# A change to a kernel

A Trainium2 kernel in Tile. Each change is traced through the code before it is run; then its result is given, and at the end why.

## The inputs

From the reference program:

~~~python
kernel_name = 'mk_pixart_resid_d2_seqx_r8_7837e1'
~~~

The reference program's inputs, by name, type and shape:

~~~text
x: float32 [16, 128, 128]
cond_1024: float32 [16, 128]
ctx_1024: float32 [16, 77, 128]
L0_xcond_attn1_wq: float32 [128, 1024]
L0_xcond_attn1_wk: float32 [128, 1024]
L0_xcond_attn1_wv: float32 [128, 1024]
L0_xcond_attn1_wo: float32 [1024, 128]
L0_xcond_attn1_bo: float32 [128]
L0_xcond_attn2_wq: float32 [128, 1024]
L0_xcond_attn2_wk: float32 [128, 1024]
L0_xcond_attn2_wv: float32 [128, 1024]
L0_xcond_attn2_wo: float32 [1024, 128]
L0_xcond_attn2_bo: float32 [128]
L0_xcond_ff_w1: float32 [128, 1024]
L0_xcond_ff_b1: float32 [1024]
L0_xcond_ff_w2: float32 [512, 128]
L0_xcond_ff_b2: float32 [128]
L0_xcond_norm1_w: float32 [128, 256]
L0_xcond_norm1_b: float32 [256]
L0_xcond_norm2_w: float32 [128, 256]
L0_xcond_norm2_b: float32 [256]
L0_xcond_norm3_w: float32 [128, 256]
L0_xcond_norm3_b: float32 [256]
L0_ffn_sg: float32 [352, 128]
L0_ffn_su: float32 [352, 128]
L0_ffn_sd: float32 [128, 352]
L0_ffn_rg: float32 [7, 352, 128]
L0_ffn_ru: float32 [7, 352, 128]
L0_ffn_rd: float32 [7, 128, 352]
L0_ffn_wr: float32 [7, 128]
L0_ffn_rb: float32 [7]
L1_xcond_q_mu: float32 [1, 1, 128]
L1_xcond_q_logsig: float32 [1, 1, 128]
L1_xcond_lnkv_g: float32 [128]
L1_xcond_lnkv_b: float32 [128]
L1_xcond_lnq_g: float32 [128]
L1_xcond_lnq_b: float32 [128]
L1_xcond_lnm_g: float32 [128]
L1_xcond_lnm_b: float32 [128]
L1_xcond_lnp_g: float32 [128]
L1_xcond_lnp_b: float32 [128]
L1_xcond_wk: float32 [128, 128]
L1_xcond_bk: float32 [128]
L1_xcond_wv: float32 [128, 128]
L1_xcond_bv: float32 [128]
L1_xcond_wq: float32 [128, 128]
L1_xcond_bq: float32 [128]
L1_xcond_wu: float32 [128, 128]
L1_xcond_bu: float32 [128]
L1_xcond_w1: float32 [128, 128]
L1_xcond_b1: float32 [128]
L1_xcond_w2: float32 [128, 128]
L1_xcond_b2: float32 [128]
L1_ffn_w_gate: float32 [128, 8]
L1_ffn_b_gate: float32 [8]
L1_ffn_W1: float32 [8, 128, 512]
L1_ffn_b1: float32 [8, 512]
L1_ffn_W2: float32 [8, 512, 128]
L1_ffn_b2: float32 [8, 128]
~~~

## The kernel

This version passes the check below. Parts that the changes do not touch are left out, as marked.

~~~python
import math
from contextlib import ExitStack
import concourse.bass as bass
import concourse.tile as tile
from concourse import mybir
from concourse._compat import with_exitstack
from concourse.ap import dram_disjoint_views
from concourse.masks import make_identity
F32 = mybir.dt.float32
I32 = mybir.dt.int32
AF = mybir.ActivationFunctionType
ALU = mybir.AluOpType
AX = mybir.AxisListType
PSUM = bass.MemoryType.PSUM
P = 128
B = 16
D = 128
NC = 77
H = 16
DH = 64
EX0 = 8
I0 = 352
EX1 = 8
M1 = 512
# ... lines 25 to 31 stand in the diff
    return (pairs + ne * (P - 1)) // P
C_NORM = 0
C_FFB1 = 6
C_LNKV, C_LNQ, C_LNM = 14, 16, 18
C_BK, C_BV, C_BQ, C_B1S = 20, 21, 22, 23
N_COLS = 24
(R_BO1, R_BO2, R_FFB2, R_QMU, R_QLS, R_LNPG, R_LNPB, R_BU, R_B2S) = range(9)
R_COND = 9
# ... lines 40 to 42 left out
def pixart_kernel(
    ctx: ExitStack,
# ... lines 45 to 50 left out
    rows: bass.AP,
    norm_w: bass.AP,
    attn_w: bass.AP,
    glu_w: bass.AP,
    moe0_w: bass.AP,
    slot_w: bass.AP,
    moe1_w: bass.AP,
    gate_w: bass.AP,
    out: bass.AP,
):
    nc = tc.nc
    V, S, G, PE = nc.vector, nc.scalar, nc.gpsimd, nc.tensor
    const = ctx.enter_context(tc.tile_pool(name="const", bufs=1))
# ... lines 64 to 107 stand in the diff
    def scratch(nm, nt):
        z = dram.tile([nt * P, D], F32, name=f"sorted_z{nm}")
        y = dram.tile([nt * P, D], F32, name=f"sorted_y{nm}")
        for j in range(0, nt, 4):
            n = min(4, nt - j)
            dma(out=z[j * P : (j + n) * P, :].rearrange("(k p) d -> p k d", p=P), in_=zero_sb[:, :n, :])
        return z, y
    ident = const.tile([P, P], F32, name="ident")
    make_identity(nc, ident)
    def col(i, p=P):
        return cols_sb[:p, i : i + 1]
# ... lines 119 to 125 stand in the diff
        V.tensor_scalar(ada_sh[:, k, :], pe[:, 1, :], col(C_NORM + 2 * k + 1), None, ALU.add)
    mhalf = const.tile([P, 4], F32, name="mhalf")
    G.memset(mhalf, -0.5)
    def small(nm, tag, p, n, lane):
        return sm.tile([P, 4], F32, name=f"{tag}{nm}", tag=f"{tag}{lane}", bufs=6 if lane == "" else 2)[:p, :n]
    def rsqrt(v, p, n, nm, lane):
        y = small(nm, "y", p, n, lane)
        G.tensor_tensor(y, v, mhalf[:p, :n], ALU.pow)
        return y
    def ln_stats(src, p, n, nm, lane=""):
        st = sm.tile([P, 4, 6], F32, name=f"st{nm}", tag=f"st{lane}", bufs=6 if lane == "" else 2)[:p, :n, :]
        for i in range(n):
            V.bn_stats(st[:, i, :], src[:, i, :])
        me, qe, mo, qo = (st[:, :, k] for k in (1, 2, 4, 5))
        dm, mean, q = (small(nm, k, p, n, lane) for k in ("dm", "mv", "qq"))
        V.tensor_tensor(dm, me, mo, ALU.subtract)
        V.scalar_tensor_tensor(q, qe, D * LN_EPS, qo, ALU.add, ALU.add)
        V.scalar_tensor_tensor(dm, dm, 0.25, dm, ALU.mult, ALU.mult)
        V.scalar_tensor_tensor(q, q, 1.0 / D, dm, ALU.mult, ALU.add)
        rs = rsqrt(q, p, n, nm, lane)
        V.tensor_tensor(mean, me, mo, ALU.add)
        V.tensor_scalar(mean, mean, 0.5, None, ALU.mult)
        return rs, mean
    def normalize(dst, src, rs, mean, n):
        for i in range(n):
# ... lines 151 to 158 stand in the diff
        normalize(dst, src, rs, mean, k)
        for i in range(k, n):
# ... lines 161 to 168 stand in the diff
    def row_add(ap, k, n):
# ... lines 170 to 277 stand in the diff
            V.tensor_scalar(
# ... lines 279 to 287 stand in the diff
            for c in range(n):
                PE.matmul(
# ... lines 290 to 339 stand in the diff
                ps[j] = wide(f"glu{g}_{c}_{j}")
# ... lines 341 to 349 stand in the diff
        m = small(nm, "m", P, 4, lane)
        V.tensor_reduce(m, lg, AX.X, ALU.max)
        V.tensor_tensor(oh, lg, m.unsqueeze(2).to_broadcast([P, 4, ne]), ALU.is_equal)
        desc = srow[:, 23 - ne : 23].unsqueeze(1).to_broadcast([P, 4, ne])
        V.tensor_tensor(oh, oh, desc, ALU.mult)
        f = small(nm, "f", P, 4, lane)
        V.tensor_reduce(f, oh, AX.X, ALU.max)
# ... lines 357 to 368 stand in the diff
        out=before, in_=before, compare_op=ALU.is_gt, fill=0.0, base=0, pattern=[[1, P]], channel_multiplier=-1
    )
    ones = rt.tile([P, P], F32, name="ones")
    G.memset(ones, 1.0)
    NTM = n_tiles(2 * PARTS[0][1] * P, EX0 - 1)
    tile0 = rt.tile([P, NTM], F32, name="tile0")
    G.iota(tile0, pattern=[[P, NTM]], base=0, channel_multiplier=0, allow_small_or_imprecise_dtypes=True)
    w_issue = []
    class Routed:
        def __init__(self, kind, part, ne, nk, w, w0):
            self.nm = nm = f"{kind}{part}_"
            self.part, self.ne, self.nk, self.w, self.w0 = part, ne, nk, w, w0
            self.b0, self.nb = PARTS[part]
# ... lines 382 to 388 stand in the diff
            self.wk = self.tile([P, nk, nb], "wk")
            V.memset(self.any[:, nb, :], 0.0)
            V.memset(self.cum[:, 0, :], 0.0)
        def tile(self, shape, tag, dt=F32):
            return rt.tile(shape, dt, name=f"{tag}{self.nm}", tag=f"{tag}{self.part}")
        def group(self, i):
            return slice(4 * i, 4 * i + 4)
        def normed(self, i, nm):
            g = self.b0 // 4 + i
            rg = r[:, 4 * g : 4 * g + 4, :]
# ... lines 399 to 405 stand in the diff
        def count(self, i):
            for b in range(4 * i, 4 * i + 4):
# ... lines 408 to 414 stand in the diff
            V.tensor_scalar(ci, pr[:, nb, :], float(P - 1), None, ALU.add)
            V.tensor_scalar(ci, ci, 7, 7, ALU.logical_shift_right, ALU.logical_shift_left)
            sc = [rt.tile([P, 16], F32, name=f"sc{nm}{k}", tag=f"sc{k}") for k in range(4)]
            for t in sc:
                V.memset(t[:, :8], 0.0)
            V.tensor_copy(sc[0][:, 8 : 8 + ne], ci)
            for k in range(3):
                V.tensor_tensor(
                    sc[k + 1][:, 8 : 8 + ne], sc[k][:, 8 : 8 + ne], sc[k][:, 8 - (1 << k) : 8 + ne - (1 << k)], ALU.add
                )
            ends, starts = sc[3][:, 8 : 8 + ne], sc[3][:, 7 : 7 + ne]
            past = rt.tile([P, NTM, 8], F32, name=f"past{nm}", tag="past")[:1, :nt, :ne]
            V.tensor_tensor(
                past, tile0[:1, :nt].unsqueeze(2).to_broadcast([1, nt, ne]),
                ends[:1].unsqueeze(1).to_broadcast([1, nt, ne]), ALU.is_ge,
            )
            te = rt.tile([1, NTM], F32, name=f"te{nm}", tag="te")[:, :nt]
# ... lines 432 to 435 left out
            at = rt.tile([P, nb, ne], F32, name=f"at{nm}", tag="at")
# ... lines 437 to 440 left out
            self.slot = self.tile([P, nk * nb], "slot", I32)
            V.tensor_copy(self.slot, sl.rearrange("p k b -> p (k b)"))
            self.ws = []
        def weights(self):
# ... lines 445 to 448 left out
            with tc.issue_after(w_issue[-1]) if w_issue else ExitStack():
# ... lines 450 to 452 left out
                w_issue.append(dma(out=w[:, : self.w.shape[1]], in_=self.w[bass.ds(row, P), :]).ins)
            self.ws.append(w)
        def scatter(self):
            for _ in range(WBUFS - 1):
                self.weights()
            nb = self.nb
            views = dram_disjoint_views(self.sz, self.nk * nb)
            for n in range(self.nk * nb):
                G.indirect_dma_start(
                    out=views[n], out_offset=bass.IndirectOffsetOnAxis(ap=self.slot[:, n : n + 1], axis=0),
                    in_=self.z[:, n % nb, :], in_offset=None,
                )
        def tiles(self, up, down):
            nt, zs, zT, acts = self.nt, {}, {}, {}
# ... lines 467 to 473 stand in the diff
                    )
                PE.transpose(t, zs[0][:, j % 4, :], ident)
                zT[j] = ph.tile([P, P], F32, name=f"zTn{self.nm}{j}", tag="zTn", bufs=3)
                S.copy(zT[j], t)
            def finish(j):
                y = psX.tile([P, D], F32, name=f"yn{self.nm}{j}", tag="x")
                ys = ph.tile([P, D], F32, name=f"ys{self.nm}{j}", tag="ysn", bufs=4)
                down(self.ws[j], acts[j], y, ys)
                self.weights()
                nc.scalar.dma_start(out=self.sy[j * P : (j + 1) * P, :], in_=ys)
            turn(0, psX.tile([P, P], F32, name=f"tn{self.nm}", tag="x"))
# ... lines 485 to 494 left out
        def combine(self, i):
            for b in range(4 * i, 4 * i + 4):
                for k in range(self.nk):
                    yb = ph.tile([P, D], F32, name=f"yg{self.nm}{b}_{k}", tag="ygn", bufs=4)
                    n = k * self.nb + b
                    G.indirect_dma_start(
                        out=yb, out_offset=None, in_=self.sy,
                        in_offset=bass.IndirectOffsetOnAxis(ap=self.slot[:, n : n + 1], axis=0),
                    )
                    rb = r[:, self.b0 + b, :]
                    V.scalar_tensor_tensor(rb, yb, self.wk[:, k, b : b + 1], rb, ALU.mult, ALU.add)
    def moe0_route(R, i):
        nm, gs, g = f"{R.nm}{i}", R.group(i), R.b0 // 4 + i
        zT = R.normed(i, nm)
        ne = EX0 - 1
        lg = router(g, zT, 0, ne, 0, nm)
        m1 = one_hot_max(lg, ne, f"a{nm}", R.oh[:, 0, gs, :], g)
# ... lines 512 to 518 left out
        V.tensor_tensor(th, m1, m2, ALU.subtract)
        S.activation(th, th, AF.Tanh, scale=0.5)
        V.tensor_scalar(R.wk[:, 0, gs], th, 0.5, 0.5, ALU.mult, ALU.add)
        V.tensor_scalar(R.wk[:, 1, gs], th, -0.5, 0.5, ALU.mult, ALU.add)
        return zT
    def silu_gate(a, gate, up, nm, n):
        th = ph.tile([P, 512], F32, name=f"th{nm}", tag="gate")[:, :n]
        S.activation(th, gate, AF.Tanh, scale=0.5)
        gs = ph.tile([P, 512], F32, name=f"gs{nm}", tag="gate2")[:, :n]
        V.scalar_tensor_tensor(gs, th, 1.0, gate, ALU.add, ALU.mult)
# ... lines 529 to 543 stand in the diff
        ps = []
        for j in range(2):
            ps.append(wide(f"gu{nm}_{j}"))
            for c in range(3):
                k = j * IP + c * P
# ... lines 549 to 555 stand in the diff
        for c in range(3):
            PE.matmul(
                y, lhsT=a[:, c * P : (c + 1) * P], rhs=w[:, 2 * IP + c * D : 2 * IP + (c + 1) * D],
                start=(c == 0), stop=(c == 2),
            )
        S.copy(ys, y)
# ... lines 562 to 588 stand in the diff
            vu[:, b0 : b0 + 4, 0:D], pu[:NC], brow[:NC, R_BU, :].unsqueeze(1).to_broadcast([NC, 4, D]), ALU.add
# ... lines 590 to 598 stand in the diff
        rs, mean = ln_stats(rg, P, 4, f"n{g}", g)
        normalize(sl, rg, rs, mean, 4)
        V.tensor_tensor(sl, sl, eqs.unsqueeze(1).to_broadcast([P, 4, D]), ALU.mult)
# ... lines 602 to 628 stand in the diff
                pl[:, i, :], lhsT=skT[:, b * NC : (b + 1) * NC], rhs=qT[:, i * P : (i + 1) * P], start=True, stop=True
            )
        mx = small(nm, "smx", NC, 4, g)
        V.tensor_reduce(mx, pl, AX.X, ALU.max)
        e = work(g, f"se{nm}", [P, 4, P])[:NC]
        V.tensor_tensor(e, pl, mx.unsqueeze(2).to_broadcast([NC, 4, P]), ALU.subtract)
        S.activation(e, e, AF.Exp, scale=SC)
        ri = small(nm, "sri", NC, 4, g)
        V.tensor_reduce(ri, e, AX.X, ALU.add)
        V.reciprocal(ri, ri)
        for i in range(4):
            G.tensor_scalar(e[:, i, :], e[:, i, :], ri[:, i : i + 1], 1e-8, ALU.mult, ALU.add)
        return e
# ... lines 642 to 648 stand in the diff
            ri = small(f"{nm}_{h}", "sru", P, 2, g)
            V.reciprocal(ri, pu[:, :, D])
            for i in range(2):
                sl = slots[:, b0 + 2 * h + i, :]
                V.scalar_tensor_tensor(sl, pu[:, i, 0:D], ri[:, i : i + 1], sl, ALU.mult, ALU.add)
    def slot_mlp_in(it, g):
        return slot_norm_t(g, f"m{it}_{g}", C_LNM)
# ... lines 656 to 672 stand in the diff
        rs, mean = ln_stats(sl, P, 4, f"p{it}_{g}", g)
        normalize_on(sl, sl, rs, mean, 4, 0, f"p{it}_{g}", g)
        for k, op in ((R_LNPG, ALU.mult), (R_LNPB, ALU.add)):
            V.tensor_tensor(sl, sl, brow[:, k, :].unsqueeze(1).to_broadcast([P, 4, D]), op)
    def moe1_route(R, i):
        nm, gs, g = f"{R.nm}{i}", R.group(i), R.b0 // 4 + i
        zT = R.normed(i, nm)
        lg = router(g, zT, 7, EX1, 7, nm)
        m = one_hot_max(lg, EX1, nm, R.oh[:, 0, gs, :], g)
        V.tensor_copy(R.any[:, gs, :], R.oh[:, 0, gs, :])
        R.count(i)
        ex = sm.tile([P, 4, 8], F32, name=f"ex{nm}", tag=f"lg2{g}", bufs=1)
        V.tensor_tensor(ex, lg, m.unsqueeze(2).to_broadcast([P, 4, EX1]), ALU.subtract)
        S.activation(ex, ex, AF.Exp)
        pm = R.wk[:, 0, gs]
        V.tensor_reduce(pm, ex, AX.X, ALU.add)
        V.reciprocal(pm, pm)
    def moe1_up(w, zT, nm):
        acts = []
        for j in range(2):
            ps = wide(f"h1{nm}_{j}")
            spare = ps[:, 3 * P :]
# ... lines 695 to 701 stand in the diff
                    S.activation(a[:, c, :], src, AF.Relu, bias=w[:, b1 : b1 + 1])
                else:
                    V.tensor_scalar(a[:, c, :], src, w[:, b1 : b1 + 1], 0.0, ALU.add, ALU.max)
                acts.append(a[:, c, :])
            if j == 0:
                yield spare
        yield acts
    def moe1_down(w, a, y, ys):
# ... lines 710 to 716 stand in the diff
        gs = range(b0 // 4, (b0 + nb) // 4)
        for g in gs:
            slot_init(g)
        for it in range(T_SLOTS):
            qs = {g: slot_query(it, g) for g in gs}
            es = {g: slot_attend(it, g, qs[g]) for g in gs}
            hs = {}
            for g in gs:
                slot_update(it, g, es[g])
                hs[g] = slot_mlp_in(it, g)
            for g in gs:
                slot_mlp(it, g, hs[g])
            for g in gs:
                slot_close(it, g)
# ... lines 731 to 740 stand in the diff
        R.scatter()
        return z
# ... lines 743 to 765 stand in the diff
    for p in range(2):
        for i in range(PARTS[p][1] // 4):
            m1[p].combine(i)
            b0 = PARTS[p][0] + 4 * i
            dma(out=outr[:, b0 : b0 + 4, :], in_=r[:, b0 : b0 + 4, :])
def _layout(a):
    import numpy as np
    cat = np.concatenate
    def chunks(w):
        return cat(np.split(w, w.shape[0] // P, axis=0), axis=1)
# ... lines 776 to 782 left out
    rows = cat(
# ... lines 784 to 800 left out
        for w1, w2, b1, b2 in zip(*[a["L1_ffn_" + n] for n in ("W1", "W2", "b1", "b2")])
# ... lines 802 to 817 left out
def kernel(**inputs):
# ... lines 819 to 825 left out
    for name, v in _layout({k: _np.asarray(v) for k, v in inputs.items()}).items():
        v = _np.ascontiguousarray(v)
        arrays[f"in_{name}_dram"] = v
        args.append(nc.dram_tensor(f"in_{name}_dram", v.shape, _mybir.dt.from_np(v.dtype), kind="ExternalInput").ap())
    args.append(nc.dram_tensor("out_0_dram", (B, P, D), _mybir.dt.float32, kind="ExternalOutput").ap())
# ... lines 831 to 834 left out
~~~

## The check

Each version is built for the chip and then run in the instruction-level simulator with its race detector on. The run must end, and the outputs must be finite and agree with the reference within bounds. A version can fail by a data race, a semaphore race, a deadlock, NaN or inf, wrong values, a read of memory that it has not written, or a refusal by the build. The simulator fills memory that was never written with NaN and refuses most reads of bytes that still belong to an earlier tile. Tile gives a tile its slot at its first write; tiles of one tag take their slots in the order in which the code first writes them, while other ready work may be reordered; a deadlock over slots is found when the kernel is built.

## Change 1, to the kernel above

~~~diff
--- before.py
+++ after.py
@@ -25,7 +25,7 @@
 T_SLOTS = 3
 LN_EPS = 1e-5
 PARTS = ((0, 12), (12, 4))
-WBUFS = 6
+WBUFS = 4
 WT = 1156
 IP = 384
 def n_tiles(pairs, ne):
@@ -64,44 +64,59 @@
     sm = ctx.enter_context(tc.tile_pool(name="sm", bufs=6))
     zp = ctx.enter_context(tc.tile_pool(name="zp", bufs=2))
     att_ctx = ExitStack()
-    psS = att_ctx.enter_context(tc.tile_pool(name="psS", bufs=2, space=PSUM))
-    psT = att_ctx.enter_context(tc.tile_pool(name="psT", bufs=2, space=PSUM))
-    psM = att_ctx.enter_context(tc.tile_pool(name="psM", bufs=2, space=PSUM))
-    x0 = const.tile([P, B, D], F32, name="x0")
     r = const.tile([P, B, D], F32, name="r")
     cols_sb = const.tile([P, N_COLS], F32, name="cols_sb")
     condT = const.tile([P, B], F32, name="condT")
-    attc = att_ctx.enter_context(tc.tile_pool(name="attc", bufs=1))
-    normw = attc.tile([P, 6, D], F32, name="normw")
-    ctxT = attc.tile([P, B * NC], F32, name="ctxT")
     brow = const.tile([P, 9, D], F32, name="brow")
     srow = const.tile([P, 23], F32, name="srow")
     gluw = const.tile([P, 12, D], F32, name="gluw")
     slotw = const.tile([P, 6, D], F32, name="slotw")
     gatew = const.tile([P, 15], F32, name="gatew")
     wsh = const.tile([P, 3 * IP], F32, name="wsh")
+    ccond = const.tile([B, D], F32, name="ccond")
     xr = x.rearrange("b s d -> s b d")
     dma = nc.sync.dma_start
-    wpool = att_ctx.enter_context(tc.tile_pool(name="w", bufs=4))
-    def load_w(src, n, name):
-        t = wpool.tile([P, n], F32, name=name, tag="w")
-        dma(out=t, in_=src)
-        return t
-    dma(out=x0[:, 0:2, :], in_=xr[:, 0:2, :])
+    class Attention:
+        def __init__(self, part, es, ring):
+            self.part, self.ring = part, ring
+            self.b0, self.nb = PARTS[part]
+            self.sb = es.enter_context(tc.tile_pool(name=f"att{part}", bufs=ring, reuse_waits="tile"))
+            px, tag = (self.sb, "x0") if part == 0 else (zp, "x")
+            self.x = px.tile([P, self.nb, D], F32, name=f"x{part}", tag=tag, bufs=part + 1)
+            self.ctxT = self.sb.tile([P, self.nb * NC], F32, name=f"ctxT{part}", bufs=1)
+            self.w = []
+        def load_x(self, b, n):
+            b0 = self.b0 + b
+            dma(out=self.x[:, b : b + n, :], in_=xr[:, b0 : b0 + n, :])
+        def load_ctx(self):
+            dma(out=self.ctxT, in_=ctx_feat[:, self.b0 * NC : (self.b0 + self.nb) * NC])
+        def load_w(self, k):
+            t = self.sb.tile([P, 2048], F32, name=f"wa{self.part}_{k}", tag=f"w{k % 2}")
+            dma(out=t, in_=attn_w[k])
+            self.w.append(t)
+    att = Attention(0, att_ctx, 2)
+    normw = att.sb.tile([P, 6, D], F32, name="normw", bufs=1)
+    att.load_x(0, 2)
     dma(out=cols_sb, in_=cols)
     dma(out=condT, in_=cond_t)
     dma(out=normw, in_=norm_w.rearrange("p (k d) -> p k d", d=D))
-    w_att = [load_w(attn_w[0], 2048, "wa0"), load_w(attn_w[1], 2048, "wa1")]
+    att.load_w(0)
+    att.load_w(1)
     dma(out=brow, in_=rows[0, 0 : 9 * D].partition_broadcast(P).rearrange("p (k d) -> p k d", d=D))
     dma(out=srow, in_=rows[0, R_SMALL * D : N_ROWS].partition_broadcast(P))
-    for b in range(2, B, 2):
-        dma(out=x0[:, b : b + 2, :], in_=xr[:, b : b + 2, :])
-    dma(out=ctxT, in_=ctx_feat)
-    w_att += [load_w(attn_w[2], 2048, "wa2"), load_w(attn_w[3], 2048, "wa3")]
+    for b in range(2, PARTS[0][1], 2):
+        att.load_x(b, 2)
+    att.load_ctx()
+    att.load_w(2)
+    att.load_w(3)
     dma(out=gluw, in_=glu_w.rearrange("p (k d) -> p k d", d=D))
     dma(out=gatew, in_=gate_w)
     dma(out=wsh, in_=moe0_w[0:P, :])
     dma(out=slotw, in_=slot_w.rearrange("p (k d) -> p k d", d=D))
+    dma(out=ccond, in_=rows[0, R_COND * D : (R_COND + B) * D].rearrange("(b d) -> b d", d=D))
+    att.psS = att_ctx.enter_context(tc.tile_pool(name="psS", bufs=2, space=PSUM))
+    att.psT = att_ctx.enter_context(tc.tile_pool(name="psT", bufs=2, space=PSUM))
+    att.psM = att_ctx.enter_context(tc.tile_pool(name="psM", bufs=2, space=PSUM))
     dram = ctx.enter_context(tc.tile_pool(name="dram", bufs=1, space=bass.MemoryType.DRAM))
     zero_sb = zp.tile([P, 4, D], F32, name="zero_sb", tag="z")
     G.memset(zero_sb, 0.0)
@@ -119,7 +134,7 @@
     ada_sc = const.tile([P, 3, B], F32, name="ada_sc")
     ada_sh = const.tile([P, 3, B], F32, name="ada_sh")
     for k in range(3):
-        pe = psM.tile([P, 2, B], F32, name=f"ada{k}", tag="mm")
+        pe = att.psM.tile([P, 2, B], F32, name=f"ada{k}", tag="mm")
         for j in range(2):
             PE.matmul(pe[:, j, :], lhsT=normw[:, 2 * k + j, :], rhs=condT, start=True, stop=True)
         V.tensor_scalar(ada_sc[:, k, :], pe[:, 0, :], col(C_NORM + 2 * k), 1.0, ALU.add, ALU.add)
@@ -151,8 +166,6 @@
             V.tensor_scalar(
                 dst[:, i, :], src[:, i, :], mean[:, i : i + 1], rs[:, i : i + 1], ALU.subtract, ALU.mult
             )
-    def t_tag(g):
-        return "t"
     def normalize_on(dst, src, rs, mean, n, k, nm, lane):
         nmr = small(nm, "nmr", P, n - k, lane)
         V.scalar_tensor_tensor(nmr, mean[:, k:n], -1.0, rs[:, k:n], ALU.mult, ALU.mult)
@@ -161,8 +174,7 @@
             S.activation(
                 dst[:, i, :], src[:, i, :], AF.Identity, bias=nmr[:, i - k : i - k + 1], scale=rs[:, i : i + 1]
             )
-    def transpose_n(z, p, n, nm, g=0):
-        t = psT.tile([P, 4, P], F32, name=f"t{nm}", tag=t_tag(g))
+    def transpose_n(z, p, n, t):
         for i in range(n):
             PE.transpose(t[:, i, :p], z[:, i, :], ident[:p, :p])
         return t
@@ -170,108 +182,154 @@
         G.tensor_tensor(ap, ap, brow[:, k, :].unsqueeze(1).to_broadcast([P, n, D]), ALU.add)
     GB = 2
     GT = GB * P
-    def attn_prologue(g, ap_):
-        ph, gi = divmod(g, B // GB)
-        b0 = gi * GB
+    def attn_query_key(A, ph, gi):
+        b0 = A.b0 + gi * GB
+        nm = f"{A.part}_{ph}_{gi}"
         rg = r[:, b0 : b0 + GB, :]
-        z = zp.tile([P, 4, D], F32, name=f"za{g}", tag="z")
+        z = zp.tile([P, 4, D], F32, name=f"za{nm}", tag="z")[:, :GB, :]
         if ph == 0:
-            xg = x0[:, b0 : b0 + GB, :]
-            rs, mean = ln_stats(xg, P, GB, f"i{g}")
+            xg = A.x[:, gi * GB : gi * GB + GB, :]
+            rs, mean = ln_stats(xg, P, GB, f"i{nm}", A.lane)
             normalize(rg, xg, rs, mean, GB)
-        rs, mean = ln_stats(rg, P, GB, f"j{g}")
+        rs, mean = ln_stats(rg, P, GB, f"j{nm}", A.lane)
         normalize(z, rg, rs, mean, GB)
         row_add(rg, R_BO1 if ph == 0 else R_BO2, GB)
-        t = transpose_n(z, P, GB, f"a{g}")
-        hT = zp.tile([P, 512], F32, name=f"ha{g}", tag="h")
+        t = transpose_n(z, P, GB, A.bank("t", [P, 4, P], f"ta{nm}"))
+        hT = zp.tile([P, 512], F32, name=f"ha{nm}", tag="h")[:, :GT]
         for i in range(GB):
             b = b0 + i
             S.activation(
                 hT[:, i * P : (i + 1) * P], t[:, i, :], AF.Identity,
                 bias=ada_sh[:, ph, b : b + 1], scale=ada_sc[:, ph, b : b + 1],
             )
-        hT = hT[:, :GT]
         nk = P if ph == 0 else NC
-        kvT = hT if ph == 0 else ctxT[:, b0 * NC : (b0 + GB) * NC]
-        wqk, wvo = w_att[2 * ph], w_att[2 * ph + 1]
-        qT = ap_.tile([P, 8, GT], F32, name=f"q{g}", tag="q")
-        kT = ap_.tile([P, 8, GT], F32, name=f"k{g}", tag="k")
-        v = ap_.tile([P, GB, H, DH], F32, name=f"v{g}", tag="v")
+        kvT = hT if ph == 0 else A.ctxT[:, gi * GB * NC : (gi + 1) * GB * NC]
+        wqk, wvo = A.w[2 * ph], A.w[2 * ph + 1]
+        qT = A.sb.tile([P, 8, GT], F32, name=f"q{nm}", tag="q")
+        kT = A.sb.tile([P, 8, GT], F32, name=f"k{nm}", tag="k")
         for dst, src, w0, n in ((qT, hT, 0, GT), (kT, kvT, 1024, GB * nk)):
             for c in range(0, 8, 2):
-                pq = psM.tile([P, 2, 256], F32, name=f"pq{g}_{w0}_{c}", tag="mm")
+                pq = A.bank("mm", [P, 2, 256], f"pq{nm}_{w0}_{c}")
                 for j in range(2):
                     w = w0 + (c + j) * P
                     PE.matmul(pq[:, j, :n], lhsT=wqk[:, w : w + P], rhs=src, start=True, stop=True)
                 S.copy(dst[:, c : c + 2, :n], pq[:, :, :n])
-        for i in range(GB):
-            for hh in range(2):
-                pv = psM.tile([P, 8, DH], F32, name=f"pv{g}_{i}_{hh}", tag="mm")
-                PE.matmul(
-                    pv[:nk].rearrange("p h d -> p (h d)"), lhsT=kvT[:, i * nk : (i + 1) * nk],
-                    rhs=wvo[:, hh * 512 : (hh + 1) * 512], start=True, stop=True,
-                )
-                S.copy(v[:nk, i, hh * 8 : (hh + 1) * 8, :], pv[:nk])
-        return dict(ph=ph, b0=b0, nk=nk, qT=qT, kT=kT, v=v, wo=wvo, g=g)
-    def scores(st, i, hg, ap_):
-        nk, nm = st["nk"], f"{st['g']}_{i}_{hg}"
-        ps = psS.tile([P, 2, 512], F32, name=f"s{nm}", tag="s")
+        return dict(b0=b0, nk=nk, qT=qT, kT=kT, kvT=kvT, w=wvo, nm=nm)
+    def attn_value(A, st, i):
+        nk, nm = st["nk"], f"{st['nm']}_{i}"
+        st["v", i] = v = A.sb.tile([P, H, DH], F32, name=f"v{nm}", tag="v", bufs=A.vbufs)
+        for hh in range(2):
+            pv = A.bank("mm", [P, 8, DH], f"pv{nm}_{hh}")
+            PE.matmul(
+                pv[:nk].rearrange("p h d -> p (h d)"), lhsT=st["kvT"][:, i * nk : (i + 1) * nk],
+                rhs=st["w"][:, hh * 512 : (hh + 1) * 512], start=True, stop=True,
+            )
+            S.copy(v[:nk, hh * 8 : (hh + 1) * 8, :], pv[:nk])
+    def scores(A, st, i, hg):
+        nk, nm = st["nk"], f"{st['nm']}_{i}_{hg}"
+        pairs = A.scores(nm)
         for j in range(4):
             for par in range(2):
                 h0, c = par * DH, 4 * hg + j
                 PE.matmul(
-                    ps[:, par, j * nk : (j + 1) * nk],
+                    pairs[par // (2 // len(pairs))][:, par % (2 // len(pairs)), j * nk : (j + 1) * nk],
                     lhsT=st["qT"][h0 : h0 + DH, c, i * P : (i + 1) * P],
                     rhs=st["kT"][h0 : h0 + DH, c, i * nk : (i + 1) * nk],
                     start=True, stop=True,
                 )
-        pv = ps[:, :, : 4 * nk].rearrange("p a (j k) -> p a j k", k=nk)
-        mx = sm.tile([P, 2, 4], F32, name=f"mx{nm}", tag="mx")
-        V.tensor_reduce(mx, pv, AX.X, ALU.max)
-        e = ap_.tile([P, 2, 4, P], F32, name=f"e{nm}", tag="e", bufs=4)[:, :, :, :nk]
-        V.tensor_tensor(e, pv, mx.unsqueeze(3).to_broadcast([P, 2, 4, nk]), ALU.subtract)
-        S.activation(e, e, AF.Exp, scale=1.0 / math.sqrt(DH))
-        ri = sm.tile([P, 2, 4], F32, name=f"ri{nm}", tag="ri")
-        V.tensor_reduce(ri, e, AX.X, ALU.add)
-        V.reciprocal(ri, ri)
-        G.tensor_tensor(e, e, ri.unsqueeze(3).to_broadcast([P, 2, 4, nk]), ALU.mult)
-        return e
-    def attend_t(st, i, hg, e, ap_):
-        nk, nm = st["nk"], f"{st['g']}_{i}_{hg}"
-        eT = ap_.tile([P, 2, 4, P], F32, name=f"eT{nm}", tag="eT", bufs=3)
+        n = 2 // len(pairs)
+        out = []
+        for k, ps in enumerate(pairs):
+            pv = ps[:, :, : 4 * nk].rearrange("p a (j k) -> p a j k", k=nk)
+            mx = sm.tile([P, 2, 4], F32, name=f"mx{nm}_{k}", tag=f"mx{A.lane}")[:, :n]
+            V.tensor_reduce(mx, pv, AX.X, ALU.max)
+            e = A.sb.tile([P, n, 4, P], F32, name=f"e{nm}_{k}", tag="e", bufs=A.ebufs)[:, :, :, :nk]
+            V.tensor_tensor(e, pv, mx.unsqueeze(3).to_broadcast([P, n, 4, nk]), ALU.subtract)
+            S.activation(e, e, AF.Exp, scale=1.0 / math.sqrt(DH))
+            ri = sm.tile([P, 2, 4], F32, name=f"ri{nm}_{k}", tag=f"ri{A.lane}")[:, :n]
+            V.tensor_reduce(ri, e, AX.X, ALU.add)
+            V.reciprocal(ri, ri)
+            G.tensor_tensor(e, e, ri.unsqueeze(3).to_broadcast([P, n, 4, nk]), ALU.mult)
+            out += [e[:, a] for a in range(n)]
+        return out
+    def attend_t(A, st, i, hg, e):
+        nk, nm = st["nk"], f"{st['nm']}_{i}_{hg}"
+        out = []
         for par in range(2):
-            t = psT.tile([P, 4, P], F32, name=f"te{nm}_{par}", tag="t")
+            t = A.bank("t", [P, 4, P], f"te{nm}_{par}")
             for j in range(4):
-                PE.transpose(t[:nk, j, :], e[:, par, j, :], ident)
-            (S.copy if par == 0 else V.tensor_copy)(eT[:nk, par], t[:nk])
-        return eT
-    def attend_v(st, i, hg, eT, oT):
-        nk, nm = st["nk"], f"{st['g']}_{i}_{hg}"
-        po = psM.tile([P, 4, P], F32, name=f"po{nm}", tag="mm")
+                PE.transpose(t[:nk, j, :], e[par][:, j, :], ident)
+            eT = A.sb.tile([P, 4, P], F32, name=f"eT{nm}_{par}", tag="eT", bufs=4)
+            (S.copy if par == 0 else V.tensor_copy)(eT[:nk], t[:nk])
+            out.append(eT)
+        return out
+    def attend_v(A, st, i, hg, eT, oT):
+        nk = st["nk"]
+        po = A.bank("mm", [P, 4, P], f"po{st['nm']}_{i}_{hg}")
         for j in range(4):
             for par in range(2):
                 PE.matmul(
-                    po[par * DH : (par + 1) * DH, j, :], lhsT=st["v"][:nk, i, 8 * hg + 2 * j + par, :],
-                    rhs=eT[:nk, par, j, :], start=True, stop=True,
+                    po[par * DH : (par + 1) * DH, j, :], lhsT=st["v", i][:nk, 8 * hg + 2 * j + par, :],
+                    rhs=eT[par][:nk, j, :], start=True, stop=True,
                 )
         (S.copy if hg == 0 else V.tensor_copy)(oT[:, 4 * hg : 4 * hg + 4, :], po)
-    def attn_project(st, i, oT):
+    def attn_project(A, st, i, oT):
         b = st["b0"] + i
-        y = psM.tile([P, D], F32, name=f"ya{st['g']}_{i}", tag="mm")
+        y = A.bank("mm", [P, D], f"ya{st['nm']}_{i}")
         for c in range(8):
             PE.matmul(
-                y, lhsT=oT[:, c, :], rhs=st["wo"][:, 1024 + c * D : 1024 + (c + 1) * D],
+                y, lhsT=oT[:, c, :], rhs=st["w"][:, 1024 + c * D : 1024 + (c + 1) * D],
                 start=(c == 0), stop=(c == 7),
             )
         V.tensor_tensor(r[:, b, :], y, r[:, b, :], ALU.add)
-    def norm_t(g, nm):
+    def attentions(A):
+        groups = [(ph, gi) for ph in range(2) for gi in range(A.nb // GB)]
+        units = [(n, i) for n in range(len(groups)) for i in range(GB)]
+        states = {}
+        def prepare(n):
+            if n < len(groups):
+                while len(A.w) < 2 * groups[n][0] + 2:
+                    A.load_w(len(A.w))
+                states[n] = attn_query_key(A, *groups[n])
+                if A.ring == 2:
+                    for i in range(GB):
+                        attn_value(A, states[n], i)
+        prepare(0)
+        e_next = [scores(A, states[0], 0, hg) for hg in range(2)]
+        late = None
+        for n, (g, i) in enumerate(units):
+            st, e, e_next = states[g], e_next, []
+            if i == 2 - A.ring:
+                prepare(g + 1)
+            nxt = units[n + 1] if n + 1 < len(units) else None
+            oT = A.sb.tile([P, 8, P], F32, name=f"oT{A.part}_{g}_{i}", tag="oT")
+            if A.ring == 2:
+                if nxt:
+                    e_next = [scores(A, states[nxt[0]], nxt[1], hg) for hg in range(2)]
+                eT = [attend_t(A, st, i, hg, e[hg]) for hg in range(2)]
+                if late:
+                    attn_project(A, *late)
+                for hg in range(2):
+                    attend_v(A, st, i, hg, eT[hg], oT)
+            else:
+                if late:
+                    attn_project(A, *late)
+                attn_value(A, st, i)
+                for hg in range(2):
+                    if nxt:
+                        e_next.append(scores(A, states[nxt[0]], nxt[1], hg))
+                    eT = attend_t(A, st, i, hg, e[hg])
+                    attend_v(A, st, i, hg, eT, oT)
+            late = (st, i, oT)
+        attn_project(A, *late)
+    def glu_prologue(g):
         rg = r[:, 4 * g : 4 * g + 4, :]
-        rs, mean = ln_stats(rg, P, 4, nm)
-        z = zp.tile([P, 4, D], F32, name=f"z{nm}", tag="z")
+        rs, mean = ln_stats(rg, P, 4, f"gl{g}", g)
+        z = zp.tile([P, 4, D], F32, name=f"zgl{g}", tag="z")
         normalize(z, rg, rs, mean, 4)
-        return transpose_n(z, P, 4, nm, g)
-    def glu_prologue(g):
-        t = norm_t(g, f"gl{g}")
+        xg = zp.tile([P, 4, D], F32, name=f"xg{g}", tag="x")
+        dma(out=xg, in_=xr[:, 4 * g : 4 * g + 4, :])
+        t = transpose_n(z, P, 4, lane(g, [P, 4, P], f"tgl{g}"))
         hT = zp.tile([P, 512], F32, name=f"hg{g}", tag="h")
         for i in range(4):
             b = 4 * g + i
@@ -279,9 +337,8 @@
                 hT[:, i * P : (i + 1) * P], t[:, i, :], ada_sc[:, 2, b : b + 1], ada_sh[:, 2, b : b + 1],
                 ALU.mult, ALU.add,
             )
-        rg = r[:, 4 * g : 4 * g + 4, :]
         row_add(rg, R_FFB2, 4)
-        G.tensor_tensor(rg, rg, x0[:, 4 * g : 4 * g + 4, :], ALU.add)
+        G.tensor_tensor(rg, rg, xg, ALU.add)
         return hT
     def token_major(y, lhs, rhs, n):
         for t in range(4):
@@ -290,50 +347,24 @@
                     y[:, t, :], lhsT=lhs(c)[:, t * P : (t + 1) * P], rhs=rhs(c),
                     start=(c == 0), stop=(c == n - 1),
                 )
-    NG = 2 * B // GB
-    ap_ = att_ctx.enter_context(tc.tile_pool(name="att", bufs=2))
-    if True:
-        units = [(g, i) for g in range(NG) for i in range(GB)]
-        states = {0: attn_prologue(0, ap_)}
-        e_next = [scores(states[0], 0, hg, ap_) for hg in range(2)]
-        late = None
-        glu_h = {}
-        for n, (g, i) in enumerate(units):
-            if i == 0:
-                if g + 1 < NG:
-                    states[g + 1] = attn_prologue(g + 1, ap_)
-                else:
-                    glu_h[0] = glu_prologue(0)
-            e = e_next
-            if n + 1 < len(units):
-                g1, i1 = units[n + 1]
-                e_next = [scores(states[g1], i1, hg, ap_) for hg in range(2)]
-            oT = ap_.tile([P, 8, P], F32, name=f"oT{g}_{i}", tag="oT")
-            eT = [attend_t(states[g], i, hg, e[hg], ap_) for hg in range(2)]
-            if late:
-                attn_project(*late)
-            for hg in range(2):
-                attend_v(states[g], i, hg, eT[hg], oT)
-            late = (states[g], i, oT)
-        attn_project(*late)
+    att.lane, att.ebufs, att.vbufs = "", 4, 4
+    att.bank = lambda tag, shape, nm: (att.psT if tag == "t" else att.psM).tile(shape, F32, name=nm, tag=tag)
+    att.scores = lambda nm: [att.psS.tile([P, 2, 512], F32, name=f"s{nm}", tag="s")]
+    attentions(att)
     att_ctx.close()
-    psS = ctx.enter_context(tc.tile_pool(name="psS2", bufs=3, space=PSUM))
-    psX = ctx.enter_context(tc.tile_pool(name="psX", bufs=1, space=PSUM))
-    psT = psM = ctx.enter_context(tc.tile_pool(name="psL", bufs=1, space=PSUM))
-    def t_tag(g):
-        return f"mm{g}"
+    psS = ctx.enter_context(tc.tile_pool(name="psS2", bufs=2, space=PSUM, reuse_waits="tile"))
+    psX = ctx.enter_context(tc.tile_pool(name="psX", bufs=1, space=PSUM, reuse_waits="tile"))
+    psL = ctx.enter_context(tc.tile_pool(name="psL", bufs=1, space=PSUM, reuse_waits="tile"))
+    def lane(g, shape, nm):
+        return psL.tile(shape, F32, name=nm, tag=f"mm{g}", bufs=1 if g < 3 else 2)
     def wide(nm):
         return psS.tile([P, 512], F32, name=nm, tag="s")
-    ph = ctx.enter_context(tc.tile_pool(name="ph", bufs=2))
-    wt = ctx.enter_context(tc.tile_pool(name="wt", bufs=WBUFS))
-    rt = ctx.enter_context(tc.tile_pool(name="rt", bufs=1))
-    slp = ctx.enter_context(tc.tile_pool(name="slp", bufs=1))
-    ctxn = slp.tile([NC, B, D], F32, name="ctxn")
-    dma(out=ctxn, in_=ctx_tok.rearrange("b n d -> n b d"))
-    cb = slp.tile([1, B, D], F32, name="cb")
-    dma(out=cb, in_=rows[0:1, R_COND * D : (R_COND + B) * D].rearrange("p (b d) -> p b d", d=D))
+    ph = ctx.enter_context(tc.tile_pool(name="ph", bufs=2, reuse_waits="tile"))
+    wt = ctx.enter_context(tc.tile_pool(name="wt", bufs=WBUFS, reuse_waits="tile"))
+    rt = ctx.enter_context(tc.tile_pool(name="rt", bufs=1, reuse_waits="tile"))
+    slp = ctx.enter_context(tc.tile_pool(name="slp", bufs=1, reuse_waits="tile"))
     def glu_body(g, hT):
-        u = ph.tile([P, 4, 512], F32, name=f"u{g}", tag="act")
+        u = [ph.tile([P, 512], F32, name=f"u{g}_{c}", tag="act", bufs=5) for c in range(4)]
         for c in range(4):
             ps = {}
             for j in (1, 0):
@@ -341,9 +372,9 @@
                 PE.matmul(ps[j], lhsT=gluw[:, 4 * j + c, :], rhs=hT, start=True, stop=True)
             ge = ph.tile([P, 512], F32, name=f"ge{g}_{c}", tag="gate")
             S.activation(ge, ps[1], AF.Gelu, bias=col(C_FFB1 + 4 + c))
-            V.scalar_tensor_tensor(u[:, c, :], ps[0], col(C_FFB1 + c), ge, ALU.add, ALU.mult)
+            V.scalar_tensor_tensor(u[c], ps[0], col(C_FFB1 + c), ge, ALU.add, ALU.mult)
         y = psX.tile([P, 4, D], F32, name=f"yg{g}", tag="x")
-        token_major(y, lambda c: u[:, c, :], lambda c: gluw[:, 8 + c, :], 4)
+        token_major(y, lambda c: u[c], lambda c: gluw[:, 8 + c, :], 4)
         rg = r[:, 4 * g : 4 * g + 4, :]
         V.tensor_tensor(rg, y, rg, ALU.add)
     def one_hot_max(lg, ne, nm, oh, lane):
@@ -357,12 +388,13 @@
         V.tensor_tensor(oh, oh, f.unsqueeze(2).to_broadcast([P, 4, ne]), ALU.is_equal)
         return m
     def router(i, zT, w0, ne, bias0, nm):
-        pl = psM.tile([P, 4, 8], F32, name=f"pl{nm}", tag=t_tag(i))
+        pl = lane(i, [P, 4, 8], f"pl{nm}")
         for t in range(4):
             PE.matmul(pl[:, t, :ne], lhsT=zT[:, t * P : (t + 1) * P], rhs=gatew[:, w0 : w0 + ne], start=True, stop=True)
         lg = sm.tile([P, 4, 8], F32, name=f"lg{nm}", tag=f"lg{i}", bufs=1)[:, :, :ne]
         V.tensor_tensor(lg, pl[:, :, :ne], srow[:, bias0 : bias0 + ne].unsqueeze(1).to_broadcast([P, 4, ne]), ALU.add)
         return lg
+    slots = slp.tile([P, B, D], F32, name="slots")
     before = rt.tile([P, P], F32, name="before")
     G.memset(before, 1.0)
     G.affine_select(
@@ -382,7 +414,7 @@
             nb = self.nb
             self.nt = n_tiles(nk * nb * P, ne)
             self.sz, self.sy = scratch(nm, self.nt)
-            self.z = self.tile([P, nb, D], "z")
+            self.z = slots[:, self.b0 : self.b0 + nb, :]
             self.oh = self.tile([P, nk, nb, ne], "oh")
             self.any = self.tile([P, nb + 1, ne], "any")
             self.cum = self.tile([P, nb + 1, ne], "cum")
@@ -399,7 +431,7 @@
             rs, mean = ln_stats(rg, P, 4, nm, g)
             z = self.z[:, self.group(i), :]
             normalize(z, rg, rs, mean, 4)
-            t = transpose_n(z, P, 4, nm, g)
+            t = transpose_n(z, P, 4, lane(g, [P, 4, P], f"t{nm}"))
             zT = rt.tile([P, 512], F32, name=f"zT{nm}", tag="zT", bufs=3)
             S.copy(zT, t.rearrange("p a b -> p (a b)"))
             return zT
@@ -408,7 +440,7 @@
                 V.tensor_tensor(self.cum[:, b + 1, :], self.cum[:, b, :], self.any[:, b, :], ALU.add)
         def sort(self):
             nm, ne, nk, nt, nb = self.nm, self.ne, self.nk, self.nt, self.nb
-            pr = psM.tile([P, nb + 1, ne], F32, name=f"rank{nm}", tag=t_tag(self.b0 // 4))
+            pr = lane(self.b0 // 4, [P, nb + 1, ne], f"rank{nm}")
             PE.matmul(pr, lhsT=before, rhs=self.any, start=True, stop=False)
             PE.matmul(pr, lhsT=ones, rhs=self.cum, start=False, stop=True)
             ci = rt.tile([P, ne], I32, name=f"ci{nm}", tag="ci")
@@ -467,7 +499,7 @@
             def turn(j, t):
                 if j % 4 == 0:
                     n = min(4, nt - j)
-                    zs[0] = rt.tile([P, 4, D], F32, name=f"zs{self.nm}{j}", tag="zs", bufs=3)
+                    zs[0] = rt.tile([P, 4, D], F32, name=f"zs{self.nm}{j}", tag="zs", bufs=2)
                     dma(
                         out=zs[0][:, :n, :],
                         in_=self.sz[j * P : (j + n) * P, :].rearrange("(k p) d -> p k d", p=P),
@@ -529,15 +561,15 @@
         V.scalar_tensor_tensor(a, gs, 0.5, up, ALU.mult, ALU.mult)
     def moe0_shared(R, i, zT):
         g = R.b0 // 4 + i
-        a = ph.tile([P, 3, 512], F32, name=f"ma{g}", tag="act")
+        a = [ph.tile([P, 512], F32, name=f"ma{g}_{c}", tag="act", bufs=5) for c in range(3)]
         for c in range(3):
             ps = [wide(f"gu{g}_{c}_{j}") for j in range(2)]
             for j in range(2):
                 w = j * IP + c * P
                 PE.matmul(ps[j], lhsT=wsh[:, w : w + P], rhs=zT, start=True, stop=True)
-            silu_gate(a[:, c, :], ps[0], ps[1], f"s{g}_{c}", 512)
+            silu_gate(a[c], ps[0], ps[1], f"s{g}_{c}", 512)
         y = psX.tile([P, 4, D], F32, name=f"ym{g}", tag="x")
-        token_major(y, lambda c: a[:, c, :], lambda c: wsh[:, 2 * IP + c * D : 2 * IP + (c + 1) * D], 3)
+        token_major(y, lambda c: a[c], lambda c: wsh[:, 2 * IP + c * D : 2 * IP + (c + 1) * D], 3)
         rg = r[:, 4 * g : 4 * g + 4, :]
         V.tensor_tensor(rg, y, rg, ALU.add)
     def moe0_up(w, zT, nm):
@@ -549,7 +581,7 @@
                 PE.matmul(ps[j][:, c * P : (c + 1) * P], lhsT=w[:, k : k + P], rhs=zT, start=True, stop=True)
             if j == 0:
                 yield ps[0][:, IP:]
-        a = ph.tile([P, IP], F32, name=f"a{nm}", tag="acts", bufs=3)
+        a = ph.tile([P, IP], F32, name=f"a{nm}", tag="acts", bufs=4)
         silu_gate(a, ps[0][:, :IP], ps[1][:, :IP], nm, IP)
         yield a
     def moe0_down(w, a, y, ys):
@@ -562,27 +594,27 @@
     W_K, W_V, W_Q, W_U, W_1, W_2 = range(6)
     skT = slp.tile([P, B * NC], F32, name="skT")
     vu = slp.tile([NC, B, D + 1], F32, name="vu")
-    slots = slp.tile([P, B, D], F32, name="slots")
     eqs = slp.tile([P, D], F32, name="eqs")
     def slot_context(g):
         b0, n = 4 * g, 4 * NC
-        cg = ctxn[:, b0 : b0 + 4, :]
+        cg = slp.tile([NC, 4, D], F32, name=f"ctx{g}", tag="ctx")
+        dma(out=cg, in_=ctx_tok.rearrange("b n d -> n b d")[:, b0 : b0 + 4, :])
         rs, mean = ln_stats(cg, NC, 4, f"c{g}", g)
         z = zp.tile([P, 4, D], F32, name=f"zc{g}", tag="z")[:NC]
         normalize(z, cg, rs, mean, 4)
-        t = transpose_n(z, NC, 4, f"c{g}", g)
+        t = transpose_n(z, NC, 4, lane(g, [P, 4, P], f"tc{g}"))
         xT = zp.tile([P, 512], F32, name=f"hc{g}", tag="h")[:, :n]
         V.tensor_scalar(
             xT.rearrange("p (b n) -> p b n", n=NC), t[:, :, :NC], col(C_LNKV), col(C_LNKV + 1), ALU.mult, ALU.add
         )
-        pk = psM.tile([P, 512], F32, name=f"pk{g}", tag=t_tag(g))
+        pk = lane(g, [P, 512], f"pk{g}")
         PE.matmul(pk[:, :n], lhsT=slotw[:, W_K, :], rhs=xT, start=True, stop=True)
         V.tensor_scalar(skT[:, b0 * NC : b0 * NC + n], pk[:, :n], col(C_BK), None, ALU.add)
-        pv = psM.tile([P, 512], F32, name=f"pvs{g}", tag=t_tag(g))
+        pv = lane(g, [P, 512], f"pvs{g}")
         PE.matmul(pv[:, :n], lhsT=slotw[:, W_V, :], rhs=xT, start=True, stop=True)
         vT = ph.tile([P, 512], F32, name=f"vT{g}", tag="gate")[:, :n]
         V.tensor_scalar(vT, pv[:, :n], col(C_BV), None, ALU.add)
-        pu = psM.tile([P, 4, D], F32, name=f"pu{g}", tag=t_tag(g))
+        pu = lane(g, [P, 4, D], f"pu{g}")
         for i in range(4):
             PE.matmul(pu[:NC, i, :], lhsT=vT[:, i * NC : (i + 1) * NC], rhs=slotw[:, W_U, :], start=True, stop=True)
         V.tensor_tensor(
@@ -590,9 +622,9 @@
         )
     def slot_prologue():
         G.memset(vu[:, :, D : D + 1], 1.0)
-        G.tensor_tensor(cb, cb, brow[:1, R_B2S, :].unsqueeze(1).to_broadcast([1, B, D]), ALU.add)
+        G.tensor_tensor(ccond, ccond, brow[:B, R_B2S, :], ALU.add)
         S.activation(eqs, brow[:, R_QLS, :], AF.Exp)
-        for g in range(4):
+        for g in range(3):
             slot_context(g)
     def slot_init(g):
         sl, rg = slots[:, 4 * g : 4 * g + 4, :], r[:, 4 * g : 4 * g + 4, :]
@@ -602,27 +634,27 @@
         row_add(sl, R_QMU, 4)
     SC = math.sqrt(D)
     def work(g, nm, shape=(P, 512)):
-        return spool.tile(list(shape), F32, name=nm, tag=f"w{g}")
+        return spools[g // 3].tile(list(shape), F32, name=nm, tag=f"w{g}")
     def slot_norm_t(g, nm, c):
         sl = slots[:, 4 * g : 4 * g + 4, :]
         rs, mean = ln_stats(sl, P, 4, nm, g)
         z = work(g, f"z{nm}", [P, 4, D])
         normalize_on(z, sl, rs, mean, 4, 2, nm, g)
-        t = transpose_n(z, P, 4, nm, g)
+        t = transpose_n(z, P, 4, lane(g, [P, 4, P], f"t{nm}"))
         hT = work(g, f"h{nm}")
         S.activation(hT, t.rearrange("p a b -> p (a b)"), AF.Identity, bias=col(c + 1), scale=col(c))
         return hT
     def slot_query(it, g):
         nm = f"q{it}_{g}"
         hT = slot_norm_t(g, nm, C_LNQ)
-        pq = psM.tile([P, 512], F32, name=f"p{nm}", tag=t_tag(g))
+        pq = lane(g, [P, 512], f"p{nm}")
         PE.matmul(pq, lhsT=slotw[:, W_Q, :], rhs=hT, start=True, stop=True)
         qT = work(g, f"qs{nm}")
         S.activation(qT, pq, AF.Identity, bias=col(C_BQ))
         return qT
     def slot_attend(it, g, qT):
         nm, b0 = f"{it}_{g}", 4 * g
-        pl = psM.tile([P, 4, P], F32, name=f"pls{nm}", tag=t_tag(g))[:NC]
+        pl = lane(g, [P, 4, P], f"pls{nm}")[:NC]
         for i in range(4):
             b = b0 + i
             PE.matmul(
@@ -642,7 +674,7 @@
     def slot_update(it, g, e):
         nm, b0 = f"{it}_{g}", 4 * g
         for h in range(2):
-            pu = psM.tile([P, 2, D + 1], F32, name=f"su{nm}_{h}", tag=t_tag(g))
+            pu = lane(g, [P, 2, D + 1], f"su{nm}_{h}")
             for i in range(2):
                 k = 2 * h + i
                 PE.matmul(pu[:, i, :], lhsT=e[:, k, :], rhs=vu[:, b0 + k, :], start=True, stop=True)
@@ -656,17 +688,15 @@
     def slot_mlp(it, g, hT):
         nm = f"{it}_{g}"
         sl = slots[:, 4 * g : 4 * g + 4, :]
-        p1 = psM.tile([P, 512], F32, name=f"p1{nm}", tag=t_tag(g))
+        p1 = lane(g, [P, 512], f"p1{nm}")
         PE.matmul(p1, lhsT=slotw[:, W_1, :], rhs=hT, start=True, stop=True)
         ge = work(g, f"sge{nm}")
         S.activation(ge, p1, AF.Gelu, bias=col(C_B1S))
-        y = psM.tile([P, 4, D], F32, name=f"ys{nm}", tag=t_tag(g))
-        PE.matmul(
-            y.rearrange("p a d -> p (a d)"), lhsT=ones[:1, :],
-            rhs=cb[:, 4 * g : 4 * g + 4, :].rearrange("p a d -> p (a d)"), start=True, stop=False,
-        )
+        y = lane(g, [P, 4, D], f"ys{nm}")
         for t in range(4):
-            PE.matmul(y[:, t, :], lhsT=ge[:, t * P : (t + 1) * P], rhs=slotw[:, W_2, :], start=False, stop=(t == 3))
+            b = 4 * g + t
+            PE.matmul(y[:, t, :], lhsT=ident[:B, b : b + 1].to_broadcast([B, P]), rhs=ccond, start=True, stop=False)
+            PE.matmul(y[:, t, :], lhsT=ge[:, t * P : (t + 1) * P], rhs=slotw[:, W_2, :], start=False, stop=True)
         V.tensor_tensor(sl, y, sl, ALU.add)
     def slot_close(it, g):
         sl = slots[:, 4 * g : 4 * g + 4, :]
@@ -695,7 +725,7 @@
             for c in range(2):
                 k = (2 * j + c) * P
                 PE.matmul(ps[:, c * P : (c + 1) * P], lhsT=w[:, k : k + P], rhs=zT, start=True, stop=True)
-            a = ph.tile([P, 2, P], F32, name=f"a{nm}_{j}", tag=f"acts{j}", bufs=3)
+            a = ph.tile([P, 2, P], F32, name=f"a{nm}_{j}", tag="acts", bufs=4)
             for c in range(2):
                 src, b1 = ps[:, c * P : (c + 1) * P], 2 * M1 + 2 * j + c
                 if j == 0:
@@ -710,7 +740,7 @@
         for c in range(4):
             PE.matmul(y, lhsT=a[c], rhs=w[:, M1 + c * D : M1 + (c + 1) * D], start=(c == 0), stop=(c == 3))
         V.tensor_tensor(ys, y, w[:, 2 * M1 + 4 : 2 * M1 + 4 + D], ALU.add)
-    spool = ctx.enter_context(tc.tile_pool(name="sp", bufs=2))
+    spools = {0: ctx.enter_context(tc.tile_pool(name="sp", bufs=2, reuse_waits="tile"))}
     outr = out.rearrange("b s d -> s b d")
     def slot_turns(part):
         b0, nb = PARTS[part]
@@ -731,10 +761,6 @@
         for g in gs:
             rg = r[:, 4 * g : 4 * g + 4, :]
             V.tensor_tensor(rg, rg, slots[:, 4 * g : 4 * g + 4, :], ALU.add)
-    def glu(g):
-        if g < 3:
-            glu_h[g + 1] = glu_prologue(g + 1)
-        glu_body(g, glu_h[g])
     def sort(R, route):
         z = [route(R, i) for i in range(R.nb // 4)]
         R.sort()
@@ -743,23 +769,38 @@
     def combine(R):
         for i in range(R.nb // 4):
             R.combine(i)
-    m0 = [Routed("m", p, EX0 - 1, 2, moe0_w, P) for p in range(2)]
+    def routed(kind, ne, nk, w, w0):
+        return [Routed(kind, p, ne, nk, w, w0) for p in range(2)]
+    m0 = routed("m", EX0 - 1, 2, moe0_w, P)
+    glu_h = {0: glu_prologue(0)}
     for g in range(3):
-        glu(g)
+        if g < 2:
+            glu_h[g + 1] = glu_prologue(g + 1)
+        glu_body(g, glu_h[g])
     zT0 = sort(m0[0], moe0_route)
-    glu(3)
+    slot_prologue()
     for i in range(3):
         moe0_shared(m0[0], i, zT0[i])
     m0[0].tiles(moe0_up, moe0_down)
+    combine(m0[0])
+    slot_turns(0)
+    with ExitStack() as es:
+        att = Attention(1, es, 1)
+        att.lane, att.ebufs, att.vbufs = "b", 6, 1
+        att.bank = lambda tag, shape, nm: lane(3, shape, nm)
+        att.scores = lambda nm: [lane(3, [P, 1, 512], f"s{nm}_{par}") for par in range(2)]
+        att.load_x(0, 4)
+        att.load_ctx()
+        attentions(att)
+    spools[1] = ctx.enter_context(tc.tile_pool(name="sp3", bufs=2, reuse_waits="tile"))
+    glu_body(3, glu_prologue(3))
     zT0 = sort(m0[1], moe0_route)
-    slot_prologue()
-    combine(m0[0])
+    slot_context(3)
     moe0_shared(m0[1], 0, zT0[0])
     m0[1].tiles(moe0_up, moe0_down)
     combine(m0[1])
-    slot_turns(0)
     slot_turns(1)
-    m1 = [Routed("n", p, EX1, 1, moe1_w, 0) for p in range(2)]
+    m1 = routed("n", EX1, 1, moe1_w, 0)
     for p in range(2):
         sort(m1[p], moe1_route)
         m1[p].tiles(moe1_up, moe1_down)
~~~

### Trace

1. Hunks in order.
 - `WBUFS` 6 to 4: depth of `wt`.
 - Set-up: `x0`, `ctxT`, `w` pools become `Attention` (tags `x0`, `w0`, `w1`, `ctxT`); `ccond` [16,128] is new; PSUM pools hang on `att`.
 - `transpose_n` takes its PSUM tile as an argument.
 - Attention code takes `A`; tags q, k, v, e, eT, oT, rings 2 or 1.
 - `glu_prologue` reloads x into `zp` tag `x`.
 - PSUM phase 2: `psS2` 3 to 2, `mm3` gets 2 bufs; `act` is split per chunk; `zs` 3 to 2; `acts` 4.
 - `Routed.z` becomes a slice of `slots`.
 - `ctxn` becomes a per-group tile `ctx`; `cb` becomes `ccond`; `slot_mlp` bias by matmul; `spools`.
 - Main order: part 1 attention (batches 12 to 15) runs after `slot_turns(0)`.

2. PSUM banks. Attention 0: `s` [P,2,512] is 2 banks × 2, plus t 2 and mm 2, total 8. Phase 2: s 2, x 1, mm0 to mm2 3, mm3 2, total 8. Both fit exactly.

3. Does SBUF hold attention 1 beside everything else? Bytes per partition.
 - const: 8192+96+64+4608+96+6144+3072+64+4608+512+512+384+32 = 28384.
 - sm: four ln tags 64×32 = 2048, st 16×96 = 1536, nmr/m/f 768, smx/sri/sru 768, mx/ri 768, lg/lg2 1024, sum 6912 plus unprinted ones.
 - zp 12288. ph: 10240+4096+4096+6144+1536+2048+2048 = 30208. wt about 4×4640 = 18560.
 - rt: before/ones/tile0 1152, per-part tags 2304, ci/sc/past/te/at 1760, zT 6144, zs 4096, sum 15456 plus unprinted ones.
 - slp: 8192+4928+8256+512+2048 = 23936. sp 12288.
 - Subtotal 148032. att1: w 16384, ctxT 1248, q and k 16384, v 4096, e 12288, eT 8192, oT 4096 = 62688. Total 210720.
 
 The Trainium skill's SBUF page gives about 208 KiB usable. The margin is about 2,100 bytes. Lines 432-435, 437-440 and 512-518 are left out; only small `sl` and `th`-like tiles are plausible there. Nothing printed exceeds the limit, though it remains thin.

4. Attention 0, ring 2. Unit (0,0): `prepare(1)` makes the second q, k and v tiles 3 and 4 of `vbufs` 4. Then e of the next unit: 2 held plus 2 new equals `ebufs` 4. eT: 2 hg × 2 par = 4. Middle unit (5,0): `prepare(6)` is phase 1, group 0, whose rows of r were projected long before. Last unit (11,1): `nxt` is None, then the final `attn_project`. Group 4's v were last read at unit (4,1), before unit (5,0) asks for new ones. All counts hold.

5. Attention 1, ring 1: is a single q/k slot overwritten too early? `if i == 2 - A.ring` means i == 1. Scores of (0,1) were issued at unit (0,0) through `nxt`, so when `prepare(1)` writes q and k nothing earlier in code still needs them later. hT: `attn_value(A, st, 1)` reads hT of group g after hT of g+1 is written; `zp` tag h has 2. v: 1 buf, rewritten after `attend_v` of the previous unit. oT: `attn_project(A, *late)` precedes the first write of the new oT. The single slots are each freed by earlier code.

6. e with `ebufs` 6: unit start holds 4; hg 0 adds 2 (6), `attend_t` frees 2, hg 1 adds 2 (6). mm3: `scores` takes both slots, par 0 and par 1, and both are emptied by the max and subtract with no mm3 tile first written between. No cycle.

7. Weights with one slot per tag. At unit (1,1), `prepare(2)` calls `load_w(2)` and `load_w(3)`. wa2 replaces wa0, whose last q/k use is done in code. wa3 replaces wa1, which `attn_value` of (1,1) and `attn_project` of (1,0) and (1,1) still read later in the code. Is that a deadlock? The wa3 DMA waits for those PE reads. `attn_query_key` only reads wa2; the last project, at unit (2,0), stands before `attn_value(A, st, i)` of that unit, the first matmul that reads wa3. x and ctxT loads precede on the sync queue, so a blocked wa3 holds up nothing those PE reads need. It is a stall, not a cycle.

8. Row tiles: par 0 and par 1 have different start partitions in `scores`. The PSUM page forbids different row tiles in one bank at once; `pairs[par // 1]` gives each its own tile, so its own bank. In part 0, index `[:, par, ...]` of [P,2,512] also separates banks.

9. r order: `prepare(2)` at unit (1,1) reads batches 12 and 13; (0,1) was projected at unit (1,0). `prepare(3)` at (2,1) reads 14 and 15, projected by (2,0). Correct data. `glu_prologue(3)` follows the whole of `attentions(att)`.

10. `slot_mlp`: `ident[:B, b : b + 1].to_broadcast([B, P])` against `ccond` gives sum over k of ident[k,b]·ccond[k,d], which is ccond[b,d] in every row. `ccond` is loaded by DMA and gets `brow[:B, R_B2S, :]` in `slot_prologue`, before any `slot_turns`. b runs to 15, inside 16 rows. Each t opens with `start=True`, which clears the whole bank's bits. Could t = 1's bias matmul slip before t = 0's second matmul, which waits for `ge`? Two TensorE instructions in one bank keep queue order, so group 0 ends before group 1 opens; clearing bits leaves data. Values stand.

11. `self.z = slots[...]`: m0[0] normalises into slots 0 to 11, scatter reads them; `slot_init` rewrites them after `combine(m0[0])`. m0[1] uses 12 to 15, disjoint. m1 writes after `V.tensor_tensor(rg, rg, slots...)`. Same-tile accesses are tracked, so no race.

12. Tag `x`: xg0 to xg2, then x1, then xg3, all [P,4,D], 2 slots, released within their users. `zero_sb` keeps one z slot until m1's scratch; every z lives only inside its own normalise and transpose, so the other slot suffices.

13. `tiles` with 4 weight slots: 3 preloaded, one more per `finish`. Lines 485-494 are left out, so the lag between up and down is not seen. A lag of up to 2 still finds `ws[j]` loaded. moe1 `acts`: two per tile, 4 slots, two tiles alive. `wide`: moe0_up holds two at once, 2 slots. Nothing printed breaks.

14. Names: `lane` is a function of the enclosing scope; functions with a parameter `lane` only pass it to `small`. `work` for g = 3 uses `spools[1]`, opened before `slot_turns(1)`. `slot_context(3)` also precedes it, so skT and vu of group 3 are written.

15. Weighing: no printed line yields a race, a cycle or a wrong operand. The remaining risks are the thin SBUF margin and the unseen lag in `tiles`. The riskiest new access is wa3 into wa1's only slot, closed by `attn_project(A, *late)` standing before `attn_value(A, st, i)`. The forecast is that the version passes.

Verdict before the run: it passes the check (chance of passing: 77 in 100).

### Result

The version passed the check.

## Why change 1 passed

A near version deadlocked:

~~~text
DeadlockException: Deadlock detected!
Tile anyn1__9232 (needed by I-9235, InstMemset from kernel.py::422) is waiting for a slot of tag 'any1' of pool 'rt' (bufs=1); all of that tag's slots are held by anym1__3444.
Tile cumn1__9233 (needed by I-9236, InstMemset from kernel.py::423) is waiting for a slot of tag 'cum1' of pool 'rt' (bufs=1); all of that tag's slots are held by cumm1__3445.
Tile wa1_3_7278 (needed by I-7279, InstDMACopy from kernel.py::95) is waiting for a slot of tag 'w1' of pool 'att1' (bufs=1); all of that tag's slots are held by wa1_1_6714.
[cut]
~~~

From that version to this one:

~~~diff
--- before.py
+++ after.py
@@ -313,4 +313,6 @@
                     attend_v(A, st, i, hg, eT[hg], oT)
             else:
+                if late:
+                    attn_project(A, *late)
                 attn_value(A, st, i)
                 for hg in range(2):
@@ -318,6 +320,4 @@
                         e_next.append(scores(A, states[nxt[0]], nxt[1], hg))
                     eT = attend_t(A, st, i, hg, e[hg])
-                    if late and hg == 0:
-                        attn_project(A, *late)
                     attend_v(A, st, i, hg, eT, oT)
             late = (st, i, oT)
~~~

Part 1 runs with `att = Attention(1, es, 1)`, so tag `w1` has one slot. At unit (1,1) `prepare(2)` calls `load_w(3)`; wa1_3 can be written only when wa1_1 is released. Three readers of wa1_1 still follow in the code: `attn_project` of (1,0), `attn_value` of (1,1), and `attn_project` of (1,1), which runs at unit (2,0) because `late` lags one unit.

At (2,0) `attn_value` is the first reader of wa1_3. The passing order puts `attn_project(A, *late)` before it, so the last reader of wa1_1 needs nothing from wa1_3 and the load can go ahead.

The near version had the projection inside the `hg == 0` pass, after `attn_value`. Its pv tiles and the projection's ya tile all come from `lane(3, ...)`, tag `mm3`, whose tiles are first written in code order. So ya stood behind pv, pv behind wa1_3, wa1_3 behind wa1_1, and wa1_1 behind the projection that writes ya. The message names the wa1_3 on wa1_1 edge; the rest of the ring is likely, read from the code. The `anyn1` and `cumn1` waits are likely knock-on: the m1 routing comes after this stall.

The deciding rule, tag order at first write, comes from the stated check, not from a skill page.

On a chip. No chip run of this version is shown, and a pass in the simulator leaves that open.

The trace in hindsight. The forecast was right. Step 7 decided it: it picked wa3 into wa1's only slot and closed it with the projection standing before `attn_value`, the very order the near version lacked. It did not spell out the shared `mm3` order that closes the ring. Step 14 is false in "only pass it to `small`": `ln_stats` also builds `tag=f"st{lane}"` and its bufs from it. The sum of 210720 bytes and the margin of about 2,100 in step 3 recount correctly; that step left unprinted tiles open, and step 13 rested on left-out lines for the lag. The pass settles that space sufficed and that the build found no slot cycle.

To carry over. When a weight ring shrinks to one slot per tag, list every reader of the old weight, the delayed ones included, and check that each comes before the first reader of the new weight wherever both write tiles of one PSUM tag.
